# A change to a kernel

A Trainium2 kernel in raw Bass. Each change is traced through the code before it is run; then its result is given, and at the end why.

## The inputs

The reference program's inputs, by name, type and shape:

~~~text
x: float32 [4, 128, 512]
ctx_512: float32 [4, 2048, 256]
L0_xattn_Wq: float32 [512, 512]
L0_xattn_bq: float32 [512]
L0_xattn_Wk: float32 [256, 512]
L0_xattn_bk: float32 [512]
L0_xattn_Wv: float32 [256, 512]
L0_xattn_bv: float32 [512]
L0_attn_D: float32 [512]
L0_attn_Lambda_re: float32 [64]
L0_attn_Lambda_im: float32 [64]
L0_attn_log_dt: float32 [512]
L0_attn_W_re: float32 [512, 64]
L0_attn_W_im: float32 [512, 64]
L0_ffn_w_gate: float32 [512, 8]
L0_ffn_b_gate: float32 [8]
L0_ffn_W1: float32 [8, 512, 2048]
L0_ffn_b1: float32 [8, 2048]
L0_ffn_W2: float32 [8, 2048, 512]
L0_ffn_b2: float32 [8, 512]
~~~

## The kernel

This version passes the check below. Parts that the changes do not touch are left out, as marked.

~~~python
from contextlib import ExitStack
import concourse.bass as bass
from concourse import mybir
F32 = mybir.dt.float32
F32R = mybir.dt.float32r
I32 = mybir.dt.int32
U32 = mybir.dt.uint32
ALU = mybir.AluOpType
ACT = mybir.ActivationFunctionType
AX = mybir.AxisListType.X
P = 128
NB, LQ, D = 4, 128, 512
LK, DC = 2048, 256
NS = 64
NE, DM = 8, 2048
DCH, CCH, MCH = D // P, DC // P, DM // P
KCH = LK // P
NQ = 4
KPQ = KCH // NQ
AH, BL = 16, 8
B_POOL = 4
HG = P // AH
MAXW = NE + (NB * LQ - NE) // P
HB_CH = 4
NB2 = 4
NSLOT = 8
NSPLIT = 4
UNITS = 4
EPS = 1e-5
ROUND = 1.5 * 2.0 ** 23
TWO_PI = 6.283185307179586
TABLES = {}
# ... lines 33 to 36 left out
    TABLES[_name] = (_at, _at + _n)
    _at += _n
TABLE_COLS = _at
COLS = 171
S_BANK = [0, 1, 2, 3]
T0, T1, T2, O_BANK = 4, 5, 6, 7
H_BANK, T_BANK, Y_BANK = (4, 5), (6, 7), 0
FILLS = [(S_BANK[d], ("wqk", d)) for d in range(DCH)] + [(O_BANK, ("bias",))]
FILLS += [((T0, T1, T2, T0)[b], ("xnT", b)) for b in range(NB)]
FILLS += [(S_BANK[c], ("q", c)) for c in range(CCH)] + [(O_BANK, ("qb",))]
def _context_fills(b, j):
    return [(T0, ("ct", b, j, 0)), (T1, ("ct", b, j, 1))]
def _score_fills(b, j):
    return (_context_fills(b, j + 1) if j + 1 < NQ else []) + [(S_BANK[j], ("s", b, j))]
def _kernel_fills():
    out = [((T0, T1)[g % 2], ("k1", g)) for g in range(8)]
    return out + [(T2, ("k2",)), (T0, ("k3", 0)), (T1, ("k3", 1))]
def _value_fills(b):
    return [(S_BANK[0] if b == NB - 1 else T2, ("anT", b)), (T0, ("av", b))]
def _freq_fills(b):
    return [(T1, ("uc", b)), (T2, ("us", b))]
def _time_fills(b):
    return [(T0, ("y", b))]
def _gate_fills(b):
    return [(T1, ("x2T", b)), (T2, ("lg", b))] if b == 0 else [(S_BANK[1], ("x2T", b)), (S_BANK[2], ("lg", b))]
# ... lines 62 to 83 left out
FILLS += (_value_fills(3) + _gate_fills(1) + _time_fills(2) + _freq_fills(3) + _gate_fills(2) + _time_fills(3)
          + _gate_fills(3) + [(T0, ("route",))] + [(S_BANK[c], ("xs", c)) for c in range(DCH)])
FILL_NO = {}
FILL_COUNT = [0] * 8
# ... lines 88 to 90 left out
def perceiver_layer(nc, x, ctx, wq_t, wk_t, bkq, wv, bv, log_dt, w_ri, lam, d_skip,
# ... lines 92 to 94 left out
    y_rows = nc.dram_tensor("y_rows", ((NB + 1) * P, D), F32, kind="Internal").ap()
    with ExitStack() as stack:
        def sb(name, shape, dt=F32):
            return stack.enter_context(nc.sbuf_tensor(name, shape, dt))
        def sem(name):
            return stack.enter_context(nc.semaphore(name))
        bank = stack.enter_context(nc.psum_tensor("bank", [P, 8, 512], F32))
        def next_at():
            return -(-nc.sbuf_base // 32) * 32
# ... lines 104 to 106 left out
        work_at = next_at()
        work = sb("work", [P, 4096])
        hbuf = sb("hbuf", [P, 1024])
        late = sb("late", [P, 5 * D])
# ... lines 111 to 114 left out
        small = sb("small", [P, 1024])
        tab = sb("tab", [P, TABLE_COLS])
        cols = sb("cols", [P, COLS])
        icols = sb("icols", [P, 24], I32)
        def table(name):
            lo, hi = TABLES[name]
            return tab[:, lo:hi]
        ident, ones = table("ident"), table("ones")
        ctx_sb = [ring[:, b, :].rearrange("p (k c) -> p k c", k=KCH) for b in range(NB)]
        a_sin = ring[:, 2:4, :].rearrange("p s (a h) -> p (s a) h", h=D)
# ... lines 125 to 127 left out
        k_parts = ring[:, 5, :].rearrange("p (b h) -> p b h", h=D)
        b_sin2 = work[:].rearrange("p (b h) -> p b h", h=D)
        xn2 = work[:, 0:2048].rearrange("p (b h) -> p b h", h=D)
        y_cos, y_sin, prod1, prod2 = (work[:, 2048 + i * D:2560 + i * D] for i in range(4))
        scratch = ring[:, 8:10, :].rearrange("p s n -> p (s n)")
        xn1 = scratch[:, 0:2048].rearrange("p (b h) -> p b h", h=D)
        probs = scratch[:, 0:2048]
        xn1_t = scratch[:, 2048:4096].rearrange("p (c n) -> p c n", c=DCH)
        probs_t = scratch[:, 2048:4096].rearrange("p (k n) -> p k n", k=KCH)
        wq_sb = scratch[:, 4096:6144].rearrange("p (e d) -> p e d", e=DCH)
        ctx_t = scratch[:, 4096:6144].rearrange("p (u c n) -> p u c n", u=2, c=CCH)
        wk_sb = scratch[:, 6144:7168].rearrange("p (e c) -> p e c", e=DCH)
        q_t = scratch[:, 6144:7168].rearrange("p (c n) -> p c n", c=CCH)
        wqk = scratch[:, 7168:8192].rearrange("p (d c) -> p d c", d=DCH)
        bv_sb = kfreq[:, 0, :]
        u_sb = wri[:, 0, :]
        xn2_t = wri[:, 1, :].rearrange("p (c n) -> p c n", c=DCH)
        an = dt_sb[:, 0:DC]
        an_t = dt_sb[:, DC:2 * DC].rearrange("p (c n) -> p c n", c=CCH)
        round_v = hbuf[:].rearrange("p (a h) -> p a h", h=D)
        wv_sb = hbuf[:].rearrange("p (c n) -> p c n", c=CCH)
        hid_t = hbuf[:].rearrange("p (y m s) -> p y m s", y=2, m=HB_CH)
        round_g = small[:].rearrange("p (a h) -> p a h", h=D)
        k_time = small[:, 0:D]
        b1_sb = small[:, 0:NE * MCH].rearrange("p (e c) -> p e c", e=NE)
        y_out = small[:, 512:1024]
        onehot = work[:, 2048:4096].rearrange("p (b s) -> p b s", b=NB)
        b2_sb = [work[:, i * D:(i + 1) * D] for i in range(NB2)]
        hid = [work[:, 2048 + i * D:2560 + i * D] for i in range(2)]
        y_tok = xn2
        w_hi = nc.alloc_sbuf_tensor_at("w_hi", [P, NSPLIT, 2, 512], F32R, offset=ring_at + NSLOT * 16384)
        w_lo = nc.alloc_sbuf_tensor_at("w_lo", [P, NSPLIT, 2, 512], F32R, offset=ring_at + (NSLOT + 1) * 16384)
        x_hi = nc.alloc_sbuf_tensor_at("x_hi", [P, DCH, P], F32R, offset=work_at + 3072 * 4)
        x_lo = nc.alloc_sbuf_tensor_at("x_lo", [P, DCH, P], F32R, offset=work_at + 3584 * 4)
        _next = [0]
        def col(n):
            _next[0] += n
            assert _next[0] <= COLS
            return cols[:, _next[0] - n:_next[0]]
        lam_c, decay, times_c = col(2), col(1), col(AH + BL + 3)
        step_l, phase_c = times_c[:, 0:AH + BL], times_c[:, AH + BL:]
        step_mag, step_ph = col(AH + BL), col(AH + BL)
        bn6, mv = col(6), col(2 * NB)
        rstd, var_eps, m_half = col(NB), col(NB), col(NB)
        bkq_sb = col(2 * DCH).rearrange("p (e k) -> p e k", k=2)
        bkq_prod, bkq_sum = col(DCH), col(1)
        qbias, wqb, q_bk = col(3), col(DCH), col(NB)
        row_stats, nbias = col(2 * NB * NQ), col(NB)
        qmax, rsum = row_stats[:, 0:NB * NQ], row_stats[:, NB * NQ:]
        rmax, rmax_q, rtot = col(1), col(1), col(1)
        spare = row_stats
        logits = tab[:, TABLES["pick"][0]:TABLES["pick"][0] + NB * NE].rearrange("p (b e) -> p b e", e=NE)
        rt0 = TABLES["cos_f"][0]
        def route(i, n):
            return tab[:, rt0 + i:rt0 + i + n]
        lmax = route(0, 4)
        lsub = route(4, 32).rearrange("p (b e) -> p b e", e=NE)
        first = route(36, 32).rearrange("p (b e) -> p b e", e=NE)
        hot = route(68, 32).rearrange("p (b e) -> p b e", e=NE)
        fmax = route(100, 4)
        psum_e, prob = route(104, 4), route(108, 4)
        rt1 = TABLES["sin_f"][0]
        lexp = tab[:, rt1:rt1 + 32].rearrange("p (b e) -> p b e", e=NE)
        nwin = tab[:, rt1 + 32:rt1 + 40]
        cum9 = tab[:, rt1 + 40:rt1 + 49]
        slot_e = tab[:, rt1 + 57:rt1 + 89].rearrange("p (b e) -> p b e", e=NE)
        slot = tab[:, rt1 + 89:rt1 + 93]
        rt2 = TABLES["cos_t"][0]
        cum_prod = tab[:, rt2:rt2 + 72].rearrange("p (e f) -> p e f", f=NE)
        slot_k = tab[:, rt2 + 72:rt2 + 88].rearrange("p (b k) -> p b k", b=NB)
        off9 = tab[:, rt2 + 88:rt2 + 97]
        win_i = icols[:, 0:NE + 1]
        off_i = icols[:, 9:17]
        row_i = icols[:, 17:21].bitcast(U32)
        wg_sb = sb("wg_sb", [P, DCH, NE])
        bg_sb = sb("bg_sb", [P, NE])
        d_sb = kfreq[0:1, 1, :]
        filled = [sem(f"bank{k}_filled") for k in range(8)]
        drained = [sem(f"bank{k}_drained") for k in range(8)]
        place_loaded = [sem(f"place{k}_loaded") for k in range(NSLOT)]
        params_loaded, tab_loaded, x_loaded = sem("params_loaded"), sem("tab_loaded"), sem("x_loaded")
        qk_loaded, bv_loaded, wri_loaded = sem("qk_loaded"), sem("bv_loaded"), sem("wri_loaded")
        wv_loaded, gate_loaded, d_loaded = sem("wv_loaded"), sem("gate_loaded"), sem("d_loaded")
        bias_loaded = sem("bias_loaded")
        b2_loaded = [sem(f"b2_{i}_loaded") for i in range(NB2)]
        dve_step = sem("dve_step")
        pool_step = sem("pool_step")
        dt_ready, step_mag_ready, step_ph_ready = sem("dt_ready"), sem("step_mag_ready"), sem("step_ph_ready")
        half_ready, zeros_ready, mags_ready = sem("half_ready"), sem("zeros_ready"), sem("mags_ready")
        a_phase_ready, b_phase_ready = sem("a_phase_ready"), sem("b_phase_ready")
        turns_ready = sem("turns_ready")
        b_phase_end_ready = sem("b_phase_end_ready")
        a_sin_ready, b_sin_ready = sem("a_sin_ready"), sem("b_sin_ready")
        wr_done, wi_done, b_sum_ready = sem("wr_done"), sem("wi_done"), sem("b_sum_ready")
        a_tab_ready, b_tab_ready = sem("a_tab_ready"), sem("b_tab_ready")
        var_ready, rstd_ready = sem("var_ready"), sem("rstd_ready")
        xn1_ready, bkq_ready, rmax_ready = sem("xn1_ready"), sem("bkq_ready"), sem("rmax_ready")
        u_ready, spec_ready, xn2_ready = sem("u_ready"), sem("spec_ready"), sem("xn2_ready")
        hot_ready, lsub_ready, lexp_ready = sem("hot_ready"), sem("lsub_ready"), sem("lexp_ready")
        windows_ready, rows_ready = sem("windows_ready"), sem("rows_ready")
        onehot_ready, pad_ready = sem("onehot_ready"), sem("pad_ready")
        x_hi_ready, xw_ready = sem("x_hi_ready"), sem("xw_ready")
        hi_ready, lo_ready = sem("hi_ready"), sem("lo_ready")
        half_filled = [sem(f"h{p}_half_filled") for p in range(2)]
        h_filled = [sem(f"h{p}_filled") for p in range(2)]
        h_copied = [sem(f"h{p}_copied") for p in range(2)]
        t_filled = [sem(f"t{p}_filled") for p in range(2)]
        h_ready = [sem(f"h{p}_ready") for p in range(2)]
        o_done = [sem(f"o{p}_done") for p in range(2)]
        y_copied, y_added, rows_sent = sem("y_copied"), sem("y_added"), sem("rows_sent")
        gathered = [sem(f"gathered{b}") for b in range(NB)]
        result_ready, result_sent = sem("result_ready"), sem("result_sent")
        def weight_place(j):
            return (4, 5, 6, 7, 0, 1, 2, 3)[j % NSLOT]
        def weight_count(j):
            return j // NSLOT + (2 if weight_place(j) < NB else 1)
        def after_fill(eng, what):
            b, n = FILL_NO[what]
            eng.wait_ge(filled[b], n)
        def after_read(eng, what):
            b, n = FILL_NO[what]
            eng.wait_ge(drained[b], n)
        def may_fill(eng, what):
            b, n = FILL_NO[what]
            if n > 1:
                eng.wait_ge(drained[b], n - 1)
            return bank[:, b, :]
        def did_fill(ins, what):
            ins.then_inc(filled[FILL_NO[what][0]], 1)
        def may_read(eng, what):
            after_fill(eng, what)
            return bank[:, FILL_NO[what][0], :]
        def did_read(ins, what):
            ins.then_inc(drained[FILL_NO[what][0]], 1)
        def sorted_tokens(eng, c, copy):
            src = may_read(eng, ("xs", c))
            did_read(copy(xs_t[:, c, 0:NB * P], src), ("xs", c))
        def window_row(offset, i):
            return nc.s_assert_within(offset + i * P, 0, NB * P,
                                      skip_runtime_bounds_check_because="windows cover only the tokens there are")
        def w1_part(e, n):
            i, g = divmod(n, 2)
            half = ring[:, weight_place(UNITS * e + i // 2), :].rearrange("p (d m) -> p d m", d=DCH)
            return half[:, 2 * g:2 * g + 2, (i % 2) * 512:(i % 2 + 1) * 512]
        def hidden_may_copy(eng, parity, w, k):
            eng.wait_ge(h_filled[parity], 2 * w + k + 3)
            eng.wait_ge(t_filled[parity], 2 * w + k + 1)
        block = stack.enter_context(nc.Block())
        @block.sync
        def _(sp):
# ... lines 278 to 280 left out
            sp.dma_start(x_sb[:], x_rows).then_inc(x_loaded, 16)
            sp.dma_start(tab[:], tables).then_inc(tab_loaded, 16)
            for b in range(NB):
                if b == 1:
# ... lines 285 to 292 left out
            def load_unit(j):
                e, u = divmod(j, UNITS)
                place = ring[:, weight_place(j), :]
                if u < 2:
                    src = w1[e].rearrange("(d p) m -> p d m", p=P)[:, :, u * 1024:(u + 1) * 1024]
                    dst = place.rearrange("p (d m) -> p d m", d=DCH)
                else:
                    src = w2[e].rearrange("(m p) n -> p m n", p=P)[:, (u - 2) * 8:(u - 1) * 8, :]
                    dst = place.rearrange("p (m n) -> p m n", m=8)
                sp.dma_start(dst, src).then_inc(place_loaded[weight_place(j)], 16)
# ... lines 303 to 312 left out
            def load_b2(e):
                sp.dma_start(b2_sb[e % NB2], b2[e].partition_broadcast(P)).then_inc(b2_loaded[e % NB2], 16)
# ... lines 315 to 317 left out
            for j in range(NSLOT, NE * UNITS):
                e, u = divmod(j - NSLOT, UNITS)
                if u == 0 and 1 <= e <= NE - NB2:
                    sp.wait_ge(y_added, last[e - 1] + 1)
                    sp.wait_ge(b2_loaded[e - 1], 16)
                    load_b2(e - 1 + NB2)
                sp.wait_ge((h_filled if u < 2 else o_done)[1], 2 * last[e] + 1 + u % 2)
                sp.wait_ge(place_loaded[weight_place(j)], 16 * (weight_count(j) - 1))
                load_unit(j)
# ... lines 327 to 333 left out
        def _(act):
# ... lines 335 to 345 left out
            for i in range(AH + BL - B_POOL):
                if i < AH:
                    dst, step, shift = a_sin[:, i, :], i, phase_c[:, 0:1]
                else:
                    dst, step, shift = b_sin2[:, i - AH + B_POOL, :], i + B_POOL, phase_c[:, 2:3]
                ins = act.activation(dst, dt_sb, ACT.Identity, scale=step_ph[:, step:step + 1], bias=shift)
                if i % 2:
                    ins.then_inc(turns_ready, 1)
            act.wait_ge(step_mag_ready, 1)
            for i in range(AH + BL):
                dst = a_tab[:, i, :] if i < AH else b_tab[:, i - AH, :]
                ins = act.activation(dst, dt_sb, ACT.Exp, scale=step_mag[:, i:i + 1])
            ins.then_inc(mags_ready, 1)
            def a_sines(i):
                act.wait_ge(a_phase_ready, 2 * i + 2)
                sines = a_sin[:, 4 * i:4 * i + 4, :]
                act.activation(sines, sines, ACT.Sin, scale=-TWO_PI).then_inc(a_sin_ready, 1)
            def b_sines(i):
                if i < 3:
                    act.wait_ge(b_phase_ready, 2 * i + 2)
                else:
                    act.wait_ge(b_phase_end_ready, (BL - B_POOL) // 2)
                sines = (b_sin1, b_sin2)[i // 2][:, 4 * (i % 2):4 * (i % 2) + 4, :]
                act.activation(sines, sines, ACT.Sin, scale=-TWO_PI).then_inc(b_sin_ready, 1)
# ... lines 370 to 374 left out
            for c in range(CCH):
                src = may_read(act, ("q", c))
                did_read(act.activation(q_t[:, c, :], src, ACT.Identity, bias=qbias[:, c:c + 1]), ("q", c))
            a_sines(2)
            b_sines(2)
            a_sines(3)
            b_sines(3)
            def softmax_exp(b):
                act.wait_ge(rmax_ready, b + 1)
                for j in range(NQ):
                    if b > 0:
                        after_fill(act, ("pT", b - 1, j))
                    src = may_read(act, ("s", b, j))
                    did_read(act.activation(probs[:, j * 512:(j + 1) * 512], src, ACT.Exp,
                                            bias=nbias[:, b:b + 1], accum_out=rsum[:, NQ * b + j:NQ * b + j + 1]),
                             ("s", b, j))
            def turned_gate_rows(b):
                src = may_read(act, ("x2T", b))
                if b > 0:
                    after_fill(act, ("lg", b - 1))
                did_read(act.activation(xn2_t, src.rearrange("p (c n) -> p c n", c=DCH), ACT.Identity), ("x2T", b))
            def context_copy(b, j):
                src = may_read(act, ("ct", b, j, 1))
                after_fill(act, ("s", b, j - 2) if j >= 2 else ("s", b - 1, j + 2))
                did_read(act.activation(ctx_t[:, j % 2, 1, :], src, ACT.Identity), ("ct", b, j, 1))
            context_copy(1, 0)
            softmax_exp(0)
            for b in range(NB):
                for j in range(NQ):
                    if j % 2:
                        src = may_read(act, ("pT", b, j))
                        if b > 0:
                            after_fill(act, ("pv", b - 1))
                        did_read(act.activation(probs_t[:, KPQ * j:KPQ * j + KPQ, :],
                                                src.rearrange("p (k n) -> p k n", k=KPQ), ACT.Identity),
                                 ("pT", b, j))
                    if b + 1 < NB and j + 1 < NQ:
                        context_copy(b + 1, j + 1)
                if b + 2 < NB:
                    context_copy(b + 2, 0)
                if b + 1 < NB:
                    softmax_exp(b + 1)
                if b == 2:
                    turned_gate_rows(0)
            turned_gate_rows(1)
            turned_gate_rows(2)
            turned_gate_rows(3)
            after_fill(act, ("k3", 1))
            act.dma_start(b1_sb, b1).then_inc(bias_loaded, 16)
            act.wait_ge(lsub_ready, 1)
            act.activation(lexp, lsub, ACT.Exp).then_inc(lexp_ready, 1)
            act.wait_ge(windows_ready, 2)
            bounds = [act.value_load(win_i[0:1, e:e + 1], min_val=0, max_val=MAXW) for e in range(NE + 1)]
            for c in range(0, DCH, 2):
                sorted_tokens(act, c, lambda dst, src: act.activation(dst, src, ACT.Identity))
            def split_high(e, w, n):
                i, g = divmod(n, 2)
                parity, k = i % 2, i // 2
                unit = UNITS * e + k
                act.wait_ge(place_loaded[weight_place(unit)], 16 * weight_count(unit))
                act.wait_ge((half_filled, h_filled)[g][parity], 2 * w + k + 2)
                act.activation(w_hi[:, n % NSPLIT, :, :], w1_part(e, n), ACT.Identity).then_inc(hi_ready, 1)
            def outputs_copy(w):
                act.wait_ge(o_done[1], 2 * w + 2)
                act.wait_ge(rows_sent, 16 * w + 16)
                act.activation(y_out, bank[:, Y_BANK, :], ACT.Identity).then_inc(y_copied, 1)
            def block_copy(w, k):
                hidden_may_copy(act, 0, w, k)
                act.activation(hid[0], bank[:, H_BANK[0], :], ACT.Identity).then_inc(h_copied[0], 1)
            def block_relu(e, w, k):
                act.wait_ge(t_filled[0], 2 * w + k + 2)
                act.wait_ge(o_done[0], 2 * w + k + 2)
                for i in range(HB_CH):
                    m = 2 * HB_CH * k + i
                    ins = act.activation(hid_t[:, 0, i, :], bank[:, T_BANK[0], i * P:(i + 1) * P], ACT.Relu,
                                         bias=b1_sb[:, e, m:m + 1])
                ins.then_inc(h_ready[0], 1)
            act.wait_ge(bias_loaded, 16)
            act.wait_ge(rows_sent, 32)
            for e in range(NE):
                with act.If(bounds[e] < bounds[e + 1]):
                    with act.Fori(bounds[e], bounds[e + 1]) as w:
                        for n in range(NSPLIT):
                            split_high(e, w, n)
                        outputs_copy(w)
                        split_high(e, w, 4)
                        block_copy(w, 0)
                        for n in range(5, 8):
                            split_high(e, w, n)
                        block_relu(e, w, 0)
                        block_copy(w, 1)
                        block_relu(e, w, 1)
            outputs_copy(bounds[NE])
        @block.vector
        def _(dve):
            steps = [0]
            def link(ins):
                steps[0] += 1
                ins.then_inc(dve_step, 1)
                dve.wait_ge(dve_step, steps[0])
# ... lines 475 to 479 left out
            def phases(turns, n, ready):
                dve.wait_ge(turns_ready, n)
                if n > 1:
                    dve.wait_ge(*((a_phase_ready, n - 1) if n <= AH // 2 + 1 else (b_phase_end_ready, n - AH // 2 - 1)))
                link(dve.tensor_scalar(round_v, turns, ROUND, None, ALU.add))
                dve.scalar_tensor_tensor(out=turns, in0=round_v, scalar=ROUND, in1=turns, op0=ALU.subtract,
                                         op1=ALU.subtract).then_inc(ready, 1)
            def a_phases(i):
                phases(a_sin[:, 2 * i:2 * i + 2, :], i + 1, a_phase_ready)
            norms = [0]
            def layer_norm(tiles, dst, meanwhile=None):
# ... lines 491 to 494 left out
                var = mv.rearrange("p (t k) -> p t k", k=2)[:, 0:n, 1:2]
                dve.tensor_scalar(var_eps[:, 0:n].unsqueeze(2), var, EPS, None, ALU.add).then_inc(var_ready, 1)
                norms[0] += 1
                if meanwhile:
                    meanwhile()
                dve.wait_ge(rstd_ready, norms[0])
                for i, t in enumerate(tiles):
                    ins = dve.tensor_scalar(dst[i], x_sb[:, t, :], mv[:, 2 * i:2 * i + 1], rstd[:, i:i + 1],
                                            ALU.subtract, ALU.mult)
                return ins
            a_phases(0)
# ... lines 506 to 508 left out
            link(dve.tensor_tensor(bkq_prod, bkq_sb[:, :, 0], bkq_sb[:, :, 1], ALU.mult))
            dve.tensor_reduce(bkq_sum, bkq_prod, AX, ALU.add).then_inc(bkq_ready, 1)
            for d in range(DCH):
                src = may_read(dve, ("wqk", d))
                dve.tensor_copy(wqk[:, d, :], src[:, 0:DC])
                did_read(dve.tensor_copy(wqb[:, d:d + 1], src[:, DC:DC + 1]), ("wqk", d))
            src = may_read(dve, ("bias",))
            did_read(dve.tensor_copy(qbias, src[:, 0:3]), ("bias",))
            a_phases(2)
            for b in range(NB):
                src = may_read(dve, ("xnT", b))
                did_read(dve.tensor_copy(xn1_t[:, :, b * P:(b + 1) * P], src.rearrange("p (c n) -> p c n", c=DCH)),
                         ("xnT", b))
            for i in range(3, AH // 2):
# ... lines 523 to 525 left out
            def value_bias():
                dve.wait_ge(xn1_ready, 1)
                dve.wait_ge(bv_loaded, 16)
                link(dve.tensor_tensor(x_sb[:], x_sb[:], bv_sb.unsqueeze(1).to_broadcast([P, NB, D]), ALU.add))
# ... lines 530 to 532 left out
            def context_read(b, j):
                for c in range(CCH if b == 0 else 1):
                    src = may_read(dve, ("ct", b, j, c))
                    if j >= 2:
                        after_fill(dve, ("s", b, j - 2))
                    elif b > 0:
                        after_fill(dve, ("s", b - 1, j + 2))
                    did_read(dve.tensor_copy(ctx_t[:, j % 2, c, :], src), ("ct", b, j, c))
            def quarter_max(b, j):
                src = may_read(dve, ("s", b, j))
                return dve.tensor_reduce(qmax[:, NQ * b + j:NQ * b + j + 1], src, AX, ALU.max)
            def row_bias(b):
                link(dve.tensor_reduce(rmax, qmax[:, NQ * b:NQ * b + NQ], AX, ALU.max))
                link(dve.tensor_tensor(rmax_q, rmax, q_bk[:, b:b + 1], ALU.add))
                dve.tensor_tensor(nbias[:, b:b + 1], q_bk[:, b:b + 1], rmax_q, ALU.subtract).then_inc(rmax_ready, 1)
            def a_table(i):
                dve.wait_ge(mags_ready, 1)
                dve.wait_ge(a_sin_ready, i // 2 + 1)
                rows = slice(2 * i, 2 * i + 2)
                return dve.tensor_tensor(a_tab[:, rows, :], a_tab[:, rows, :], a_sin[:, rows, :], ALU.mult)
# ... lines 553 to 564 left out
            def b_sum():
                dve.wait_ge(wi_done, 1)
                dve.wait_ge(wr_done, 1)
                dve.tensor_tensor(b_sin1, b_sin1, b_sin2, ALU.add).then_inc(b_sum_ready, 1)
            def b_table():
                dve.wait_ge(b_sum_ready, 1)
                dve.wait_ge(mags_ready, 1)
                dve.tensor_tensor(b_tab, b_tab, b_sin1, ALU.mult).then_inc(b_tab_ready, 1)
# ... lines 573 to 588 left out
            def attention_out(b):
                src = may_read(dve, ("pv", b))
                link(dve.tensor_reduce(rtot, rsum[:, NQ * b:NQ * b + NQ], AX, ALU.add))
                link(dve.reciprocal(rtot, rtot))
                if b == 0:
                    dve.wait_ge(b_phase_ready, (BL + B_POOL) // 2)
                did_read(dve.tensor_scalar(an, src[:, 0:DC], rtot, None, ALU.mult), ("pv", b))
            def values_turned(b):
                src = may_read(dve, ("anT", b))
                did_read(dve.tensor_copy(an_t, src[:, 0:DC].rearrange("p (c n) -> p c n", c=CCH)), ("anT", b))
            def values_added(b):
                src = may_read(dve, ("av", b))
                did_read(dve.tensor_tensor(x_sb[:, b, :], src, x_sb[:, b, :], ALU.add), ("av", b))
                after_read(dve, ("av", b))
                if b == 0:
                    dve.wait_ge(wr_done, 1)
                layer_norm([b], [u_sb]).then_inc(u_ready, 1)
            def freq_reads(b):
                uc, us = may_read(dve, ("uc", b)), may_read(dve, ("us", b))
                kc, ks = kfreq[:, 0, :], kfreq[:, 1, :]
                dve.tensor_tensor(prod1, uc, ks, ALU.mult)
                did_read(dve.tensor_tensor(y_cos, uc, kc, ALU.mult), ("uc", b))
                dve.tensor_tensor(prod2, us, ks, ALU.mult)
                did_read(dve.tensor_tensor(y_sin, us, kc, ALU.mult), ("us", b))
                after_read(dve, ("us", b))
                dve.tensor_tensor(y_cos, y_cos, prod2, ALU.subtract)
                dve.tensor_tensor(y_sin, y_sin, prod1, ALU.add).then_inc(spec_ready, 1)
            def time_reads(b):
                src = may_read(dve, ("y", b))
                did_read(dve.tensor_tensor(x_sb[:, b, :], src, x_sb[:, b, :], ALU.add), ("y", b))
                after_read(dve, ("y", b))
                layer_norm([b], [xn2[:, b, :]]).then_inc(xn2_ready, 1)
            def gate_reads(b):
                dve.wait_ge(gate_loaded, 32)
                src = may_read(dve, ("lg", b))
                did_read(dve.tensor_tensor(logits[:, b, :], src[:, 0:NE], bg_sb[:], ALU.add), ("lg", b))
            for b in range(NB):
                for j in range(NQ):
                    if j % 2 == 0:
                        src = may_read(dve, ("pT", b, j))
                        if b > 0:
                            after_fill(dve, ("pv", b - 1))
                        did_read(dve.tensor_copy(probs_t[:, KPQ * j:KPQ * j + KPQ, :],
                                                 src.rearrange("p (k n) -> p k n", k=KPQ)), ("pT", b, j))
                    if b + 1 < NB:
# ... lines 634 to 642 left out
                    value_bias()
                    b_sum()
                if b >= 1:
                    values_turned(b - 1)
                    values_added(b - 1)
                if b == 1:
                    b_table()
                if b >= 2:
                    time_reads(b - 2)
                attention_out(b)
                if b == 1:
                    kernel_reads()
                if b == 3:
                    values_turned(3)
                if b >= 1:
                    freq_reads(b - 1)
                if b == 2:
                    gate_reads(0)
            values_added(3)
            gate_reads(1)
            time_reads(2)
            freq_reads(3)
            gate_reads(2)
            time_reads(3)
            gate_reads(3)
            def per_e(v):
                return v.unsqueeze(2).to_broadcast([P, NB, NE])
            after_read(dve, ("lg", 3))
            link(dve.tensor_reduce(lmax, logits, AX, ALU.max))
            link(dve.tensor_tensor(first, logits, per_e(lmax), ALU.is_equal))
            link(dve.tensor_tensor(first, first, table("rank_e").unsqueeze(1).to_broadcast([P, NB, NE]), ALU.mult))
            link(dve.tensor_reduce(fmax, first, AX, ALU.max))
            dve.tensor_tensor(hot, first, per_e(fmax), ALU.is_equal).then_inc(hot_ready, 1)
            dve.tensor_tensor(lsub, logits, per_e(lmax), ALU.subtract).then_inc(lsub_ready, 1)
            src = may_read(dve, ("route",))
            ranks = src[:, 0:NB * NE].rearrange("p (b e) -> p b e", e=NE)
            counts = src[:, NB * NE:NB * NE + NE]
            before = table("before_e").rearrange("p (e f) -> p e f", f=NE)
            link(dve.tensor_tensor(cum_prod, before, counts.unsqueeze(1).to_broadcast([P, NE + 1, NE]), ALU.mult))
            link(dve.tensor_reduce(off9, cum_prod, AX, ALU.add))
            dve.tensor_scalar(nwin, counts, P / 2 - 0.5, 1.0 / P, ALU.add, ALU.mult)
            did_read(dve.tensor_tensor(slot_e, ranks, off9[:, 0:NE].unsqueeze(1).to_broadcast([P, NB, NE]), ALU.add),
                     ("route",))
            after_read(dve, ("route",))
            link(dve.tensor_tensor(slot_e, slot_e, hot, ALU.mult))
            link(dve.tensor_reduce(slot, slot_e, AX, ALU.add))
            link(dve.tensor_tensor(slot_k, slot.unsqueeze(2).to_broadcast([P, NB, NB]),
                                   table("blocks").unsqueeze(1).to_broadcast([P, NB, NB]), ALU.subtract))
            for b in range(NB):
                dve.tensor_tensor(onehot[:, b, :].rearrange("p (k s) -> p k s", k=NB),
                                  table("iota").unsqueeze(1).to_broadcast([P, NB, P]),
                                  slot_k[:, b, :].unsqueeze(2).to_broadcast([P, NB, P]), ALU.is_equal) \
                    .then_inc(onehot_ready, 1)
            link(dve.tensor_scalar(nwin, nwin, ROUND, None, ALU.add))
            link(dve.tensor_scalar(nwin, nwin, ROUND, None, ALU.subtract))
            link(dve.tensor_tensor(cum_prod, before, nwin.unsqueeze(1).to_broadcast([P, NE + 1, NE]), ALU.mult))
            link(dve.tensor_reduce(cum9, cum_prod, AX, ALU.add))
            dve.tensor_copy(win_i, cum9).then_inc(windows_ready, 1)
            dve.tensor_copy(off_i, off9[:, 0:NE]).then_inc(windows_ready, 1)
            dve.tensor_copy(row_i, slot).then_inc(rows_ready, 1)
            one_ahead = [*h_copied, *t_filled, *h_ready, y_added]
            for i, s in enumerate(one_ahead + 2 * (half_filled + h_filled + o_done)):
                dve.memset(spare[:, i:i + 1], 0.0).then_inc(s, 1)
            dve.wait_ge(lexp_ready, 1)
            link(dve.tensor_reduce(psum_e, lexp, AX, ALU.add))
            link(dve.reciprocal(prob, psum_e))
            dve.memset(xs_t[:, :, NB * P:], 0.0).then_inc(pad_ready, 1)
            dve.wait_ge(windows_ready, 2)
# ... lines 711 to 715 left out
            for c in range(DCH):
                after_read(dve, ("xs", c))
            dve.wait_ge(pad_ready, 1)
            dve.wait_ge(bias_loaded, 16)
            def split_low(e, w, n):
                dve.wait_ge(hi_ready, 8 * w + n + 1)
                dve.tensor_tensor(w_lo[:, n % NSPLIT, :, :], w1_part(e, n), w_hi[:, n % NSPLIT, :, :], ALU.subtract) \
                    .then_inc(lo_ready, 1)
            def block_copy(w, k):
                hidden_may_copy(dve, 1, w, k)
                dve.tensor_copy(hid[1], bank[:, H_BANK[1], :]).then_inc(h_copied[1], 1)
            def block_relu(e, w, k):
                dve.wait_ge(t_filled[1], 2 * w + k + 2)
                dve.wait_ge(o_done[1], 2 * w + k + 2)
                for i in range(HB_CH):
                    m = HB_CH * (2 * k + 1) + i
                    ins = dve.tensor_scalar(hid_t[:, 1, i, :], bank[:, T_BANK[1], i * P:(i + 1) * P],
                                            b1_sb[:, e, m:m + 1], 0.0, ALU.add, ALU.max)
                ins.then_inc(h_ready[1], 1)
            for e in range(NE):
# ... lines 736 to 738 left out
                with dve.If(bounds[e] < bounds[e + 1]):
                    with dve.Fori(bounds[e], bounds[e + 1]) as w:
                        x_win = xs_t[:, :, bass.ds(window_row(offset, w - bounds[e]), P)]
                        dve.tensor_copy(x_hi[:], x_win).then_inc(x_hi_ready, 1)
                        dve.wait_ge(x_hi_ready, w + 1)
                        dve.tensor_tensor(x_lo[:], x_win, x_hi[:], ALU.subtract).then_inc(xw_ready, 1)
                        for n in range(6):
                            split_low(e, w, n)
# ... lines 747 to 752 left out
            for b in range(NB):
                dve.wait_ge(gathered[b], 16)
                dve.scalar_tensor_tensor(out=x_sb[:, b, :], in0=y_tok[:, b, :], scalar=prob[:, b:b + 1],
                                         in1=x_sb[:, b, :], op0=ALU.mult, op1=ALU.add).then_inc(result_ready, 1)
        @block.gpsimd
        def _(pool):
            steps = [0]
            def link(ins):
                steps[0] += 1
                ins.then_inc(pool_step, 1)
                pool.wait_ge(pool_step, steps[0])
            def inverse_root(k):
                pool.wait_ge(var_ready, k)
                pool.tensor_tensor(rstd, var_eps, m_half, ALU.pow).then_inc(rstd_ready, 1)
            pool.wait_ge(dt_ready, 2)
            pool.wait_ge(step_ph_ready, 1)
            for i in range((BL + B_POOL) // 2):
# ... lines 770 to 779 left out
                link(pool.tensor_scalar(round_g, round_g, -ROUND, 1.0, ALU.add, ALU.mult))
                pool.tensor_tensor(turns, round_g, turns, ALU.subtract).then_inc(b_phase_ready, 1)
            pool.wait_ge(b_phase_ready, (BL + B_POOL) // 2)
            pool.memset(y_out, 0.0).then_inc(zeros_ready, 1)
# ... lines 784 to 799 left out
            for e in range(NE):
                pool.wait_ge(b2_loaded[e % NB2], 16 * (e // NB2 + 1))
                with pool.If(bounds[e] < bounds[e + 1]):
                    with pool.Fori(bounds[e], bounds[e + 1]) as w:
                        first_row = window_row(offsets[e], w - bounds[e])
                        pool.wait_ge(y_copied, w + 2)
                        pool.tensor_tensor(y_out, y_out, b2_sb[e % NB2], ALU.add).then_inc(y_added, 1)
                        pool.wait_ge(y_added, w + 2)
                        pool.dma_start(y_rows[bass.ds(first_row, P), :], y_out).then_inc(rows_sent, 16)
# ... lines 809 to 816 left out
        def _(pe):
            def col_slice(c):
                return slice(c * P, (c + 1) * P)
            pe.wait_ge(qk_loaded, 48)
# ... lines 821 to 857 left out
            def turn_context(b, j):
                if j == 0:
                    pe.wait_ge(place_loaded[b], 16)
                for c in range(CCH):
                    dst = may_fill(pe, ("ct", b, j, c))
                    for k in range(KPQ):
                        ins = pe.transpose(dst[:, col_slice(k)], ctx_sb[b][:, KPQ * j + k, col_slice(c)], ident)
                    did_fill(ins, ("ct", b, j, c))
            def scores(b, j):
                dst = may_fill(pe, ("s", b, j))
                for c in range(CCH):
                    if b == 0 and j == 0:
                        after_read(pe, ("q", c))
                    after_read(pe, ("ct", b, j, c))
                    ins = pe.matmul(dst, q_t[:, c, col_slice(b)], ctx_t[:, j % 2, c, :], start=c == 0, stop=c == CCH - 1)
                did_fill(ins, ("s", b, j))
            def turn_probs(b, j):
                after_read(pe, ("s", b, j))
                dst = may_fill(pe, ("pT", b, j))
                for k in range(KPQ):
                    ins = pe.transpose(dst[:, col_slice(k)], probs[:, col_slice(KPQ * j + k)], ident)
                did_fill(ins, ("pT", b, j))
            def probs_context(b):
                dst = may_fill(pe, ("pv", b))
                for j in range(NQ):
                    after_read(pe, ("pT", b, j))
                    for k in range(KPQ * j, KPQ * j + KPQ):
                        ins = pe.matmul(dst[:, 0:DC], probs_t[:, k, :], ctx_sb[b][:, k, :],
                                        start=k == 0, stop=k == KCH - 1)
                did_fill(ins, ("pv", b))
# ... lines 888 to 910 left out
            def values(b):
                dst = may_fill(pe, ("anT", b))
                after_read(pe, ("pv", b))
                for c in range(CCH):
                    ins = pe.transpose(dst[:, col_slice(c)], an[:, col_slice(c)], ident)
                did_fill(ins, ("anT", b))
                dst = may_fill(pe, ("av", b))
                pe.wait_ge(wv_loaded, 16)
                after_read(pe, ("anT", b))
                for c in range(CCH):
                    ins = pe.matmul(dst, an_t[:, c, :], wv_sb[:, c, :], start=c == 0, stop=c == CCH - 1)
                did_fill(ins, ("av", b))
            def to_frequency(b):
                pe.wait_ge(u_ready, b + 1)
                for what, name in ((("uc", b), "cos_f"), (("us", b), "sin_f")):
                    dst = may_fill(pe, what)
                    did_fill(pe.matmul(dst, table(name), u_sb, start=True, stop=True), what)
            def to_time(b):
                pe.wait_ge(spec_ready, b + 1)
                dst = may_fill(pe, ("y", b))
                pe.matmul(dst, table("cos_t"), y_cos, start=True, stop=False)
                did_fill(pe.matmul(dst, table("sin_t"), y_sin, start=False, stop=True), ("y", b))
            def gate(b):
                pe.wait_ge(xn2_ready, b + 1)
                dst = may_fill(pe, ("x2T", b))
                for c in range(DCH):
                    ins = pe.transpose(dst[:, col_slice(c)], xn2[:, b, col_slice(c)], ident)
                did_fill(ins, ("x2T", b))
                dst = may_fill(pe, ("lg", b))
                pe.wait_ge(gate_loaded, 32)
                after_read(pe, ("x2T", b))
                for c in range(DCH):
                    ins = pe.matmul(dst[:, 0:NE], xn2_t[:, c, :], wg_sb[:, c, :], start=c == 0, stop=c == DCH - 1)
                did_fill(ins, ("lg", b))
# ... lines 945 to 961 left out
                if b >= 2:
                    to_time(b - 2)
                probs_context(b)
                if b == 1:
                    kernel_products()
                if b >= 1:
                    to_frequency(b - 1)
                if b == 2:
                    gate(0)
            values(3)
            gate(1)
            to_time(2)
            to_frequency(3)
            gate(2)
            to_time(3)
            gate(3)
            dst = may_fill(pe, ("route",))
            pe.wait_ge(hot_ready, 1)
            for b in range(NB):
                for s in range(b + 1):
                    pe.matmul(dst[:, b * NE:(b + 1) * NE], ones if s < b else table("earlier"), hot[:, s, :],
                              start=s == 0, stop=s == b)
            for s in range(NB):
                ins = pe.matmul(dst[:, NB * NE:NB * NE + NE], ones, hot[:, s, :], start=s == 0, stop=s == NB - 1)
            did_fill(ins, ("route",))
            for c in range(DCH):
                dst = may_fill(pe, ("xs", c))
                for b in range(NB):
                    pe.wait_ge(onehot_ready, b + 1)
                    ins = pe.matmul(dst, xn2[:, b, col_slice(c)], onehot[:, b, :], start=b == 0, stop=b == NB - 1)
                did_fill(ins, ("xs", c))
            def weights(e, u):
                j = UNITS * e + u
                pe.wait_ge(place_loaded[weight_place(j)], 16 * weight_count(j))
                return ring[:, weight_place(j), :]
            def hidden(e, w, i):
                parity, k = i % 2, i // 2
                pe.wait_ge(h_copied[parity], 2 * w + k + 1)
                for g in range(2):
                    n = 2 * i + g
                    pe.wait_ge(lo_ready, 8 * w + n + 1)
                    products = [(x, part, c) for x, part in ((x_hi, w_hi), (x_lo, w_hi), (x_hi, w_lo)) for c in range(2)]
                    for q, (x, part, c) in enumerate(products):
                        ins = pe.matmul(bank[:, H_BANK[parity], :], x[:, 2 * g + c, :], part[:, n % NSPLIT, c, :],
                                        start=n % 2 == 0 and q == 0, stop=n % 2 == 1 and q == len(products) - 1)
                    ins.then_inc((half_filled, h_filled)[g][parity], 1)
            def turn_hidden(w, i):
                parity, k = i % 2, i // 2
                pe.wait_ge(h_copied[parity], 2 * w + k + 2)
                pe.wait_ge(h_ready[parity], 2 * w + k + 1)
                for c in range(HB_CH):
                    ins = pe.transpose(bank[:, T_BANK[parity], col_slice(c)], hid[parity][:, col_slice(c)], ident)
                ins.then_inc(t_filled[parity], 1)
            def output(e, w, i):
                parity, k = i % 2, i // 2
                w2_half = weights(e, 2 + k).rearrange("p (m n) -> p m n", m=8)
                pe.wait_ge(h_ready[parity], 2 * w + k + 2)
                for c in range(HB_CH):
                    m = HB_CH * i + c
                    ins = pe.matmul(bank[:, Y_BANK, :], hid_t[:, parity, c, :], w2_half[:, m % 8, :], start=m == 0,
                                    stop=m == MCH - 1)
                ins.then_inc(o_done[parity], 1)
# ... lines 1024 to 1044 left out
def shape_tables():
    import numpy as np
    t = np.zeros((P, TABLE_COLS), np.float32)
    def put(name, value):
        lo, hi = TABLES[name]
        t[:, lo:hi] = value
    p = np.arange(P)
    angle = np.pi * (((2 * p[None, :] + 1) * p[:, None]) % (4 * P)) / (2 * P)
    put("ident", np.eye(P))
    put("ones", 1.0)
    put("cos_f", np.cos(angle))
    put("sin_f", np.sin(angle))
    put("cos_t", np.cos(angle.T) / P)
    put("sin_t", np.sin(angle.T) / P)
    put("pick", np.arange(P + BL - 1)[None, :] == (BL * (p // HG) + BL - 1)[:, None])
    put("own", np.arange(HG)[None, :] == (p % HG)[:, None])
# ... lines 1061 to 1066 left out
def time_tables():
    import numpy as np
    p = np.arange(P)
    times = np.tile(np.concatenate([BL * np.arange(AH), np.arange(BL)]), (P, 1))
    turns = np.where(p[:, None] < NS, [[0.25, 0.25, 0.5]], [[0.0, 0.5, 0.75]])
    return np.concatenate([times, turns], 1).astype(np.float32)
def kernel(**inputs):
# ... lines 1074 to 1102 left out
    args = [nc.dram_tensor(k, v.shape, mybir.dt.from_np(v.dtype), kind="ExternalInput").ap()
            for k, v in arrays.items()]
    out = nc.dram_tensor("out", (NB * LQ, D), F32, kind="ExternalOutput").ap()
# ... lines 1106 to 1109 left out
~~~

## The check

Each version is built for the chip and then run in the instruction-level simulator with its race detector on. The run must end, and the outputs must be finite and agree with the reference within bounds. A version can fail by a data race, a semaphore race, a deadlock, NaN or inf, wrong values, a read of memory that it has not written, or a refusal by the build. The simulator fills memory that was never written with NaN and refuses most reads of bytes that still belong to an earlier tile.

## Change 1, to the kernel above

~~~diff
--- before.py
+++ after.py
@@ -151,7 +151,6 @@
         k_time = small[:, 0:D]
         b1_sb = small[:, 0:NE * MCH].rearrange("p (e c) -> p e c", e=NE)
         y_out = small[:, 512:1024]
-        onehot = work[:, 2048:4096].rearrange("p (b s) -> p b s", b=NB)
         b2_sb = [work[:, i * D:(i + 1) * D] for i in range(NB2)]
         hid = [work[:, 2048 + i * D:2560 + i * D] for i in range(2)]
         y_tok = xn2
@@ -159,6 +158,9 @@
         w_lo = nc.alloc_sbuf_tensor_at("w_lo", [P, NSPLIT, 2, 512], F32R, offset=ring_at + (NSLOT + 1) * 16384)
         x_hi = nc.alloc_sbuf_tensor_at("x_hi", [P, DCH, P], F32R, offset=work_at + 3072 * 4)
         x_lo = nc.alloc_sbuf_tensor_at("x_lo", [P, DCH, P], F32R, offset=work_at + 3584 * 4)
+        xn2_hi = [w_hi[:, b, 0, :] for b in range(NB)]
+        xn2_lo = [w_lo[:, b, 0, :] for b in range(NB)]
+        onehot = [w_hi[:, b, 1, :] for b in range(NB)]
         _next = [0]
         def col(n):
             _next[0] += n
@@ -183,7 +185,8 @@
         lmax = route(0, 4)
         lsub = route(4, 32).rearrange("p (b e) -> p b e", e=NE)
         first = route(36, 32).rearrange("p (b e) -> p b e", e=NE)
-        hot = route(68, 32).rearrange("p (b e) -> p b e", e=NE)
+        hot_2d = route(68, 32)
+        hot = hot_2d.rearrange("p (b e) -> p b e", e=NE)
         fmax = route(100, 4)
         psum_e, prob = route(104, 4), route(108, 4)
         rt1 = TABLES["sin_f"][0]
@@ -196,6 +199,8 @@
         cum_prod = tab[:, rt2:rt2 + 72].rearrange("p (e f) -> p e f", f=NE)
         slot_k = tab[:, rt2 + 72:rt2 + 88].rearrange("p (b k) -> p b k", b=NB)
         off9 = tab[:, rt2 + 88:rt2 + 97]
+        rt3 = TABLES["sin_t"][0]
+        seq_before = tab[:, rt3:rt3 + (NB + 1) * NE].rearrange("p (b e) -> p b e", e=NE)
         win_i = icols[:, 0:NE + 1]
         off_i = icols[:, 9:17]
         row_i = icols[:, 17:21].bitcast(U32)
@@ -223,6 +228,7 @@
         var_ready, rstd_ready = sem("var_ready"), sem("rstd_ready")
         xn1_ready, bkq_ready, rmax_ready = sem("xn1_ready"), sem("bkq_ready"), sem("rmax_ready")
         u_ready, spec_ready, xn2_ready = sem("u_ready"), sem("spec_ready"), sem("xn2_ready")
+        xn2_hi_ready, xn2_lo_ready = sem("xn2_hi_ready"), sem("xn2_lo_ready")
         hot_ready, lsub_ready, lexp_ready = sem("hot_ready"), sem("lsub_ready"), sem("lexp_ready")
         windows_ready, rows_ready = sem("windows_ready"), sem("rows_ready")
         onehot_ready, pad_ready = sem("onehot_ready"), sem("pad_ready")
@@ -416,9 +422,17 @@
                     softmax_exp(b + 1)
                 if b == 2:
                     turned_gate_rows(0)
+            def rows_high(b):
+                act.wait_ge(xn2_ready, b + 1)
+                act.activation(xn2_hi[b], xn2[:, b, :], ACT.Identity).then_inc(xn2_hi_ready, 1)
             turned_gate_rows(1)
+            after_fill(act, ("pv", 3))
+            rows_high(0)
+            rows_high(1)
             turned_gate_rows(2)
+            rows_high(2)
             turned_gate_rows(3)
+            rows_high(3)
             after_fill(act, ("k3", 1))
             act.dma_start(b1_sb, b1).then_inc(bias_loaded, 16)
             act.wait_ge(lsub_ready, 1)
@@ -450,6 +464,7 @@
                                          bias=b1_sb[:, e, m:m + 1])
                 ins.then_inc(h_ready[0], 1)
             act.wait_ge(bias_loaded, 16)
+            after_fill(act, ("xs", DCH - 1))
             act.wait_ge(rows_sent, 32)
             for e in range(NE):
                 with act.If(bounds[e] < bounds[e + 1]):
@@ -658,13 +673,21 @@
                     freq_reads(b - 1)
                 if b == 2:
                     gate_reads(0)
+            def rows_low(b):
+                dve.wait_ge(xn2_hi_ready, b + 1)
+                dve.wait_ge(xn2_ready, b + 1)
+                dve.tensor_tensor(xn2_lo[b], xn2[:, b, :], xn2_hi[b], ALU.subtract).then_inc(xn2_lo_ready, 1)
             values_added(3)
             gate_reads(1)
             time_reads(2)
             freq_reads(3)
             gate_reads(2)
+            rows_low(0)
+            rows_low(1)
             time_reads(3)
+            rows_low(2)
             gate_reads(3)
+            rows_low(3)
             def per_e(v):
                 return v.unsqueeze(2).to_broadcast([P, NB, NE])
             after_read(dve, ("lg", 3))
@@ -674,22 +697,26 @@
             link(dve.tensor_reduce(fmax, first, AX, ALU.max))
             dve.tensor_tensor(hot, first, per_e(fmax), ALU.is_equal).then_inc(hot_ready, 1)
             dve.tensor_tensor(lsub, logits, per_e(lmax), ALU.subtract).then_inc(lsub_ready, 1)
+            link(dve.memset(seq_before[:, 0, :], 0.0))
             src = may_read(dve, ("route",))
             ranks = src[:, 0:NB * NE].rearrange("p (b e) -> p b e", e=NE)
-            counts = src[:, NB * NE:NB * NE + NE]
+            seq_counts = src[:, NB * NE:2 * NB * NE].rearrange("p (b e) -> p b e", e=NE)
+            for b in range(NB):
+                link(dve.tensor_tensor(seq_before[:, b + 1, :], seq_before[:, b, :], seq_counts[:, b, :], ALU.add))
+            counts = seq_before[:, NB, :]
+            did_read(dve.tensor_tensor(slot_e, seq_before[:, 0:NB, :], ranks, ALU.add), ("route",))
             before = table("before_e").rearrange("p (e f) -> p e f", f=NE)
             link(dve.tensor_tensor(cum_prod, before, counts.unsqueeze(1).to_broadcast([P, NE + 1, NE]), ALU.mult))
             link(dve.tensor_reduce(off9, cum_prod, AX, ALU.add))
             dve.tensor_scalar(nwin, counts, P / 2 - 0.5, 1.0 / P, ALU.add, ALU.mult)
-            did_read(dve.tensor_tensor(slot_e, ranks, off9[:, 0:NE].unsqueeze(1).to_broadcast([P, NB, NE]), ALU.add),
-                     ("route",))
             after_read(dve, ("route",))
+            link(dve.tensor_tensor(slot_e, slot_e, off9[:, 0:NE].unsqueeze(1).to_broadcast([P, NB, NE]), ALU.add))
             link(dve.tensor_tensor(slot_e, slot_e, hot, ALU.mult))
             link(dve.tensor_reduce(slot, slot_e, AX, ALU.add))
             link(dve.tensor_tensor(slot_k, slot.unsqueeze(2).to_broadcast([P, NB, NB]),
                                    table("blocks").unsqueeze(1).to_broadcast([P, NB, NB]), ALU.subtract))
             for b in range(NB):
-                dve.tensor_tensor(onehot[:, b, :].rearrange("p (k s) -> p k s", k=NB),
+                dve.tensor_tensor(onehot[b].rearrange("p (k s) -> p k s", k=NB),
                                   table("iota").unsqueeze(1).to_broadcast([P, NB, P]),
                                   slot_k[:, b, :].unsqueeze(2).to_broadcast([P, NB, P]), ALU.is_equal) \
                     .then_inc(onehot_ready, 1)
@@ -977,18 +1004,16 @@
             gate(3)
             dst = may_fill(pe, ("route",))
             pe.wait_ge(hot_ready, 1)
-            for b in range(NB):
-                for s in range(b + 1):
-                    pe.matmul(dst[:, b * NE:(b + 1) * NE], ones if s < b else table("earlier"), hot[:, s, :],
-                              start=s == 0, stop=s == b)
-            for s in range(NB):
-                ins = pe.matmul(dst[:, NB * NE:NB * NE + NE], ones, hot[:, s, :], start=s == 0, stop=s == NB - 1)
+            pe.matmul(dst[:, 0:NB * NE], table("earlier"), hot_2d, start=True, stop=True)
+            ins = pe.matmul(dst[:, NB * NE:2 * NB * NE], ones, hot_2d, start=True, stop=True)
             did_fill(ins, ("route",))
             for c in range(DCH):
                 dst = may_fill(pe, ("xs", c))
                 for b in range(NB):
                     pe.wait_ge(onehot_ready, b + 1)
-                    ins = pe.matmul(dst, xn2[:, b, col_slice(c)], onehot[:, b, :], start=b == 0, stop=b == NB - 1)
+                    pe.wait_ge(xn2_lo_ready, b + 1)
+                    pe.matmul(dst, xn2_hi[b][:, col_slice(c)], onehot[b], start=b == 0, stop=False)
+                    ins = pe.matmul(dst, xn2_lo[b][:, col_slice(c)], onehot[b], start=False, stop=b == NB - 1)
                 did_fill(ins, ("xs", c))
             def weights(e, u):
                 j = UNITS * e + u
~~~

### Trace

**Step 1. The hunks.**
- Views: `onehot` leaves `work[:, 2048:4096]` and becomes a list `w_hi[:, b, 1, :]`. New lists are `xn2_hi` = `w_hi[:, b, 0, :]` and `xn2_lo` = `w_lo[:, b, 0, :]`, all F32R.
- `hot_2d` is the flat [P, 32] view of `hot`. `seq_before` is 40 columns at the start of table `sin_t`.
- Semaphores `xn2_hi_ready` and `xn2_lo_ready` are added.
- ScalarE: `rows_high(0..3)`, `after_fill(act, ("pv", 3))`, and `after_fill(act, ("xs", DCH - 1))` before the window loop.
- VectorE: `rows_low(0..3)`, a memset and four adds into `seq_before`, `counts` taken from SBUF, and `slot_e` built in two adds.
- TensorE: route becomes two matmuls (columns 0:32 and 32:64 of T0); each xs step becomes a hi and a lo matmul.

**Step 2. Which bytes do the new views cover?** `w_hi` has 4·2·512·4 = 16384 bytes at slot 8, and `w_lo` the same at slot 9. In `scratch` floats, `xn2_hi[0..3]` start at 0, 1024, 2048, 3072, and `onehot[0..3]` at 512, 1536, 2560, 3584. `xn2_lo[0..3]` start at 4096, 5120, 6144, 7168. Each is 512 wide, so they are disjoint. Their most recent earlier tenants are `probs`, `probs_t`, `ctx_t`, `q_t` and `wqk`. Weight loads use places 0 to 7 only.

**Step 3. Can `rows_high(0)` overwrite live `probs` or `probs_t`?** It is preceded by `after_fill(act, ("pv", 3))`. That fill is attached to the last matmul of `probs_context(3)`, which comes after `after_read(pe, ("pT", 3, j))` for every j. The probability transposes were issued earlier on TensorE, whose matmuls complete in program order. VectorE's copies into `probs_t` are covered by those same drained counts. ScalarE's own last writes of `probs` were waited for by TensorE through `after_read(pe, ("s", b, j))`. This closes.

**Step 4. Can `rows_low` overwrite live `ctx_t` or `q_t`?** `dve.wait_ge(xn2_hi_ready, b + 1)` needs a `rows_high`, which needs pv(3). The scores of batch 3 must complete before its probabilities exist, and these are the last printed readers of `ctx_t` and `q_t`. ScalarE's writes into `ctx_t` lie before those scores through `after_read(pe, ("ct", b, j, c))`. `wqk` belongs to the query phase. Closed by the wait on `xn2_hi_ready`.

**Step 5. Are the sources ready?** `rows_high(b)` waits `xn2_ready >= b + 1`, raised by the last instruction of the layer norm in `time_reads(b)`. `rows_low(b)` waits for it too, so VectorE's same-engine read-after-write has a completion wait. TensorE waits for `xn2_lo_ready >= b + 1`; the low part was issued after a wait for the high part, so one wait carries both. For `onehot`, TensorE has `onehot_ready >= b + 1`.

**Step 6. Does a wait circle arise?** ScalarE order is turned(1), pv(3), high(0), high(1), turned(2), high(2), turned(3), high(3).
- high(0) and high(1) need `xn2_ready` at 1 and 2. `time_reads(0)` and `time_reads(1)` run in the VectorE loop at b = 2 and 3.
- VectorE's `gate_reads(2)` needs lg(2), hence turned(2), which stands behind high(1) only. `rows_low(0)` and `rows_low(1)` follow.
- high(2) needs `time_reads(2)`, already issued before `gate_reads(2)`. `rows_low(2)` stands after `time_reads(3)`, which needs TensorE's `to_time(3)`; this does not depend on high(2).
- `gate_reads(3)` needs turned(3), which stands behind high(2); high(2) needs nothing later. `rows_low(3)` waits for high(3), whose need `xn2_ready >= 4` is met by `time_reads(3)`.
No cycle.

**Step 7. One-hot writes.** VectorE writes `onehot[b]` after `may_read(dve, ("route",))`, filled by TensorE after pv(3). The old `probs` bytes are therefore free, and `xn2_hi` bytes do not overlap. The [P, 512] view splits into 4·128, matching `iota` and `slot_k` broadcasts. Values 0 and 1 survive F32R rounding.

**Step 8. Does the window loop overwrite these operands too soon?** ScalarE's first `split_high` writes `w_hi[:, 0]`, which holds `xn2_hi[0]` and `onehot[0]`. xs(3) reads them last. Its sorted copies cover only c = 0 and 2, but the new `after_fill(act, ("xs", DCH - 1))` covers c = 3. VectorE writes `w_lo` after `after_read(dve, ("xs", c))` for all four c. Closed on both engines.

**Step 9. Is `sin_t` free for `seq_before`?** The last printed reader is the sine matmul of `to_time(3)`, which carries y(3)'s fill. `time_reads(3)` waits for that before the memset. `put("sin_t", ...)` uses a 128-column angle, so 40 columns fit. Other views sit in `pick`, `cos_f`, `sin_f` and `cos_t`. Some table and load lines are left out; nothing printed claims these columns.

**Step 10. Route arithmetic.** The first matmul gives, for block b, the earlier tokens in that sequence alone; the second gives per-sequence counts. `seq_before[0]` = 0, then b = 0 gives c0, b = 1 gives c0+c1, and b = 3 gives the total in row 4. For b = 2, rank plus c0+c1 equals the old `ones`, `ones`, `earlier` sum. Adding `off9` afterwards gives the old slot. `counts` equals the old four-fold sum.

**Step 11. Route's PSUM bits.** Both matmuls start with a flag in one bank. The Trainium skill's PSUM page says this clears bits, not data, so columns 0:32 keep their values; neither group accumulates again. Reads follow the second matmul's fill.

**Step 12. Route on VectorE.** Each add takes one PSUM tensor (`seq_counts` or `ranks`) and one SBUF tensor, which is legal. Memset and adds are all linked. `slot_e` is the last PSUM reader and drains T0, and `after_read(dve, ("route",))` precedes its reuse. `off9` is linked. Could `nwin`, unlinked, be read stale? Linked operations on `slot_e`, `slot` and `slot_k` stand between it and its rounding, and the skill calls this queue strict FIFO.

**Step 13. The xs matmuls.** Shapes are [128,128] F32R and [128,512] F32R into one 512-column fp32 bank. Start holds only for hi at b = 0, stop only for lo at b = 3: eight accumulating matmuls. High plus the rounded remainder retains nearly full fp32, as with `x_hi`/`x_lo`; routing already used logits. Both operands are written as F32R by ScalarE or VectorE, like `w_hi`/`w_lo` in `hidden`.

**Step 14. Released memory.** `b2_sb` and `y_tok` still reuse `xn2`. The new reads of `xn2` precede `xn2_lo_ready`, hence xs fills; the first b2 load's wait is left out, but any wait on the xs fills covers the new readers. `hid` and `x_hi` no longer share with `onehot`, and two more semaphores stay below the 256 on the core, of which some are reserved.

**Step 15. Weighing.** No fault remains. The riskiest access is ScalarE's first write of `w_hi` over operands of xs(3), closed by `after_fill(act, ("xs", DCH - 1))`. The forecast is that the version passes, with residual doubt in unseen aliases of `sin_t` and in precision.

Verdict before the run: it passes the check (chance of passing: 88 in 100).

### Result

The version passed the check.

## Why change 1 passed

A near version failed with a data race:

~~~text
RaceCondition: Single-core race (core 0)
WRITE(w_hi_49) without proper synchronization with prior op READ(w_hi_49) which is PE instruction #547, but this WRITE is only synchronized with PE instructions through #545.
Prior Instruction I-3874 :  PE Matmult out=[dt.float32@bank_set+1536:[[4096, 128], [1, 512]]] in=[dt.float32r@w_hi_49_set+512:[[4096, 128], [1, 512]], dt.float32r@w_lo_50_set+384:[[4096, 128], [1, 128]]] start_tensor_calc=False stop_tensor_calc=False tile_size=(128, 128) tile_position=(0, 0) 
[cut]
~~~

From that version to this one (the hunks that bear on the fault; 4 others are left out):

~~~diff
--- before.py
+++ after.py
@@ -462,4 +465,5 @@
                 ins.then_inc(h_ready[0], 1)
             act.wait_ge(bias_loaded, 16)
+            after_fill(act, ("xs", DCH - 1))
             act.wait_ge(rows_sent, 32)
             for e in range(NE):
~~~

ScalarE's first `split_high` writes `w_hi[:, 0, :, :]`, elements 0 to 1023: `xn2_hi[0]` and `onehot[0]`. TensorE reads both through `xs` c = 3. ScalarE's sorted copies, `range(0, DCH, 2)`, wait only for c = 0 and 2. `after_fill(act, ("xs", DCH - 1))` supplies the missing order, because that fill is raised by the last matmul of c = 3.

The near version lacks that line. Its message names PE #547: output `bank_set+1536` is bank 3 (3·512), inputs `w_hi_49_set+512` (`onehot[0]`) and `w_lo_50_set+384` (`xn2_lo[0]`, columns 384 to 511), so the low matmul of c = 3, b = 0. The write was synchronized only through #545, likely the last matmul of c = 2. The printed part of the message, which is cut, names no writer instruction; `split_high(e, w, 0)` is the likely one. The later waits there, `bias_loaded` and `rows_sent` at 32, did not order it.

The rule, from the message, is that a write needs a wait covering every earlier read of those bytes by another engine; the Trainium skill's architecture page adds that engines synchronize only through semaphores. VectorE's `w_lo` writes follow `after_read` on all four c. Chip behaviour: not run.

The trace in hindsight. Step 8 decided it, and step 15 named the same line. Step 12 has two false sentences. "Each add takes one PSUM tensor": five do (four `seq_before` adds and the first `slot_e` add), while the `off9` add takes two SBUF tensors. "Memset and adds are all linked": the first `slot_e` add is not; its completion is awaited by `after_read(dve, ("route",))`. Step 6 says turned(2) stands "behind high(1) only", but the `pv` wait, turned(1) and high(0) stand ahead too; the circle still does not arise. Step 14's b2 load wait and step 9's freedom of `sin_t` rested on left-out lines. The pass settles both, and precision, for the simulator's inputs only.

To carry over. When matmul operands move into a buffer that another engine later refills, check that the refilling engine's waits reach the last matmul reading it, not only the fills whose results that engine happens to copy.
